# A change to a kernel

A Trainium2 kernel in raw Bass for eight cores. Each change is traced through the code before it is run; then its result is given, and at the end why.

## The inputs

From the reference program:

~~~python
kernel_name = 'mk_prb_d1_jaxref_1024_64761f'
def setup_inputs(seed: int = 0):
    np.random.seed(seed)
    _w = jnp.asarray
    def _L0_attn_setup():
        import jax, jax.numpy as jnp
        import numpy as np
        key = jax.random.key(seed)
        ks = jax.random.split(key, 5)
        B, T, D = (4, 4096, 1024)
        x = jax.random.normal(ks[0], (B, T, D), dtype=jnp.float32)
        Wqkv = jax.random.normal(ks[1], (D, 3 * D), dtype=jnp.float32) * D ** (-0.5)
        bqkv = jax.random.normal(ks[2], (3 * D,), dtype=jnp.float32) * 0.02
        Wout = jax.random.normal(ks[3], (D, D), dtype=jnp.float32) * D ** (-0.5)
        bout = jax.random.normal(ks[4], (D,), dtype=jnp.float32) * 0.02
        return {'x': x, 'Wqkv': Wqkv, 'bqkv': bqkv, 'Wout': Wout, 'bout': bout}
    _L0_attn_in = _L0_attn_setup()
    def _L0_ffn_setup():
        import jax, jax.numpy as jnp
        import numpy as np
        D_IN, D_HID = (1024, 4096)
        def _ternary(key, shape):
            return jax.random.randint(key, shape, -1, 2).astype(jnp.float32)
        def _tlin(x, w, s):
            return jnp.einsum('bsi,oi->bso', x, w) * s
        key = jax.random.key(seed)
        ks = jax.random.split(key, 12)
        inv = lambda fan: 1.0 / np.sqrt(fan).astype(np.float32)
        return {'x': jax.random.normal(ks[0], (4, 2048, D_IN), dtype=jnp.float32), 'w1_w': _ternary(ks[1], (D_HID, D_IN)), 'w1_s': jax.random.uniform(ks[2], (D_HID,), dtype=jnp.float32) * inv(D_IN), 'w2_w': _ternary(ks[3], (D_HID, D_IN)), 'w2_s': jax.random.uniform(ks[4], (D_HID,), dtype=jnp.float32) * inv(D_IN), 'h1_w': _ternary(ks[5], (D_HID, D_HID)), 'h1_s': jax.random.uniform(ks[6], (D_HID,), dtype=jnp.float32) * inv(D_HID), 'h2_w': _ternary(ks[7], (D_HID, D_HID)), 'h2_s': jax.random.uniform(ks[8], (D_HID,), dtype=jnp.float32) * inv(D_HID), 'w3_w': _ternary(ks[9], (D_IN, D_HID)), 'w3_s': jax.random.uniform(ks[10], (D_IN,), dtype=jnp.float32) * inv(D_HID)}
    _L0_ffn_in = _L0_ffn_setup()
    _d = {
        "L0_attn_x": _L0_attn_in["x"],
        "L0_attn_Wqkv": _L0_attn_in["Wqkv"],
        "L0_attn_bqkv": _L0_attn_in["bqkv"],
        "L0_attn_Wout": _L0_attn_in["Wout"],
        "L0_attn_bout": _L0_attn_in["bout"],
        "L0_ffn_w1_w": _L0_ffn_in["w1_w"],
        "L0_ffn_w1_s": _L0_ffn_in["w1_s"],
        "L0_ffn_w2_w": _L0_ffn_in["w2_w"],
        "L0_ffn_w2_s": _L0_ffn_in["w2_s"],
        "L0_ffn_h1_w": _L0_ffn_in["h1_w"],
        "L0_ffn_h1_s": _L0_ffn_in["h1_s"],
        "L0_ffn_h2_w": _L0_ffn_in["h2_w"],
        "L0_ffn_h2_s": _L0_ffn_in["h2_s"],
        "L0_ffn_w3_w": _L0_ffn_in["w3_w"],
        "L0_ffn_w3_s": _L0_ffn_in["w3_s"],
    }
    _x0 = _d["L0_attn_x"]
    _d["L0_attn_x"] = jax.random.normal(jax.random.fold_in(jax.random.key(seed), 1), (4, 4096, 1024), dtype=_x0.dtype)
    del _x0
    return _d
~~~

## The kernel

This version passes the check below. Parts that the changes do not touch are left out, as marked.

~~~python
import numpy as np
import ml_dtypes
import concourse.bass as bass
import concourse.mybir as mybir
from concourse.bass_utils import run_bass_kernel_spmd
from contextlib import ExitStack
F32 = mybir.dt.float32
BF16 = mybir.dt.bfloat16
F16 = mybir.dt.float16
AF = mybir.ActivationFunctionType
ALU = mybir.AluOpType
B, T, D, H = 4, 4096, 1024, 4096
NCORES = 8
TT = 1024
DC = D // 128
HC = H // 128
# ... lines 17 to 22 stand in the diff
OPERAND = [
    {1: 0, 2: 2, 3: 5, 4: 6, 5: 1, 6: 3, 7: 4},
    {1: 7, 2: 9, 3: 10, 4: 3, 5: 8, 6: 0, 7: 1},
# ... lines 26 to 29 left out
NR = 9
class Ring:
# ... lines 32 to 34 left out
    def add(self, key):
        self.at[key] = len(self.items)
        self.items.append(key)
def ring_order():
    ring = Ring()
    for i in range(4):
        for kind in ("k", "q", "v"):
# ... lines 42 to 44 left out
    for t in range(2):
        for u in range(16):
            ring.add(("w1", t, u))
            ring.add(("w2", t, u))
            if t == 0 and u >= WO_FROM:
                ring.add(("wo",) + divmod(u - WO_FROM, 4))
        for g in range(NG):
            for part in ("S1", "A11", "A21", "A22", "A12"):
                ring.add((part, t, g))
# ... lines 54 to 88 stand in the diff
    x_hbm = nc.dram_tensor("x_fm", [D, T], F32, kind="ExternalInput").ap()
    wqkv = nc.dram_tensor("wqkv_t", [12, 128, 2048], F32, kind="ExternalInput").ap()
    wout = nc.dram_tensor("wout_t", [4, 128, 2048], F32, kind="ExternalInput").ap()
    w1 = nc.dram_tensor("w1_t", [16, 128, 2048], F32, kind="ExternalInput").ap()
    w2 = nc.dram_tensor("w2_t", [16, 128, 2048], F32, kind="ExternalInput").ap()
# ... lines 94 to 96 left out
    consts = nc.dram_tensor("consts", [128, 168], F32, kind="ExternalInput").ap()
    ones_h = nc.dram_tensor("ones_bf", [128, 128], BF16, kind="ExternalInput").ap()
# ... lines 99 to 101 left out
    RING = ring_order()
    PLACE, BEFORE = psum_order()
    with ExitStack() as ctx:
        en = ctx.enter_context
        cst = en(nc.sbuf_tensor("cst", [128, 168], F32))
        ones_sb = en(nc.sbuf_tensor("ones_sb", [128, 128], BF16))
        kv_acc = en(nc.sbuf_tensor("kv_acc", [128, 8], F32))
        kvp = en(nc.sbuf_tensor("kvp", [128, 8], F32))
        blk = en(nc.sbuf_tensor("blk", [128, 11 * 8192], F16))
        ring = en(nc.sbuf_tensor("ring", [128, NR * 2048], F16))
        ta = en(nc.sbuf_tensor("ta", [128, 512], F32))
        tb = en(nc.sbuf_tensor("tb", [128, 512], F32))
        tu = en(nc.sbuf_tensor("tu", [128, 512], F32))
        ps = en(nc.psum_tensor("ps", [128, 4096], F32))
        BK, BV, BO, S1C, S2C, H1C, H2C, S3C = 8, 16, 24, 32, 64, 96, 128, 160
        def block(b, lo=0, n=8192):
            return blk[:, b * 8192 + lo:b * 8192 + lo + n]
        def chunk(b, c, n=1):
            return block(b, c * 512, n * 512)
        def f32_at(b, lo, n):
            return block(b, lo // 2, 2 * n).bitcast(F32)
# ... lines 123 to 128 stand in the diff
        rstd_b = f32_at(5, 8192, TT)
        rq_b = f32_at(5, 12288, TT)
        rstdn_b = f32_at(6, 0, TT)
        prod = f32_at(6, 4096, TT)
        qbuf = [block(7), block(8)]
        xn_buf = [block(9), block(10)]
        xo = [f32_at(10, j * 4096, TT) for j in range(4)]
        sil = [ta[:, :].bitcast(F16), tb[:, :].bitcast(F16)]
        pt = [f32_at(1, j * 2048, 512) for j in range(8)]
        ot = [f32_at(3, j * 2048, 512) for j in range(8)]
        quads = blk[:, :].rearrange("p (b c t) -> p b c t", b=11, c=16)
        def rows(buf, c, n=TT):
# ... lines 141 to 156 stand in the diff
        s_save = sem("s_save")
# ... lines 158 to 186 stand in the diff
            t, g = divmod(G, NG)
            layer = 0 if g < 16 else 1 if g < 32 else 2
            return t, layer, g - LAYER_BASE[layer]
# ... lines 190 to 196 left out
            return t * 12 + layer * 4 + q + 1
        def taken(key):
            kind, i, n = key
# ... lines 200 to 210 stand in the diff
                return s_var, i + 1
            if kind == "w1":
                return s_sil, i * HC + n + 1
            if kind == "w2":
                return s_A, i * HC + n + 1
            return s_add, n + 1
# ... lines 217 to 223 stand in the diff
                return s_mm[kind], i * HC + 2 * n + 2
            if kind == "wo":
                return s_wo, i * DC + 2 * n + 2
# ... lines 227 to 230 left out
        count = [0] * NR
        for pos, (kind, _, _) in enumerate(RING.items):
# ... lines 233 to 235 left out
        def landed(eng, key):
            pos = RING.at[key]
            eng.wait_ge(s_w[pos % NR], fills[pos])
            return slot(pos)
        def weight_source(kind, i, n):
            if kind in ("k", "q", "v"):
                return wqkv[{"q": 0, "k": 4, "v": 8}[kind] + n, :, :]
            if kind in ("w1", "w2", "wo"):
                return {"w1": w1, "w2": w2, "wo": wout}[kind][n, :, :]
            quarter = ("A11", "A21", "A22", "A12").index(kind)
            layer, j = where(n)[1:]
            return (h1, h2, w3)[layer][j * 4 + quarter, :, :]
        def pool_program(po):
# ... lines 249 to 254 stand in the diff
                        po.wait_ge(s_S[2], ring_done(pos - NR)[1])
                po.dma_start(out=slot(pos), in_=weight_source(kind, i, n)).then_inc(s_w[pos % NR], 16)
        def out_rows(j, q):
            return j + (4 if q in (21, 22) else 0)
        Y = [(t, j, q) for t in range(2) for j in range(4) for q in (11, 22, 21, 12)]
        Y_AT = {key: n for n, key in enumerate(Y)}
        def y_place(t, j, q):
# ... lines 262 to 279 stand in the diff
                    sp.wait_ge(s_po[n % 4], 16 * (n // 4))
                sp.dma_start(out=xo[n % 4], in_=x_hbm[c * 128:(c + 1) * 128, t * TT:(t + 1) * TT]
# ... lines 282 to 284 left out
            for n in range(2 * DC):
                t, c = divmod(n, DC)
                sp.wait_ge(s_add, n + 1)
# ... lines 288 to 291 left out
            for j in range(4):
                sp.wait_ge(s_po[j], 64)
            def load_part(n):
                t, j, q = Y[n]
                r, col = y_place(t, j, q)
                sp.dma_start(out=pt[n % 8], in_=part_h[r, col]).then_inc(s_pt[n % 8], 16)
            for t in range(2):
                sp.wait_ge(s_P[7], group_of(t, 1, 15) + 1)
                if t == 0:
                    sp.wait_ge(s_P[2], group_of(0, 1, 15) + 1)
                    sp.dma_start(out=xn_buf[0], in_=xn1_h).then_inc(s_load, 16)
                for n in range(16 * t, 16 * t + 8):
                    load_part(n)
                for n in range(16 * t, 16 * t + 16):
                    _, j, q = Y[n]
                    r, col = y_place(t, j, q)
                    sp.wait_ge(s_y[q], t * 4 + j + 1)
                    sp.dma_start(out=out_h[r, col], in_=ot[n % 8]).then_inc(s_ot[n % 8], 16)
                    if n + 8 < 16 * t + 16:
                        load_part(n + 8)
            for j in range(8):
# ... lines 313 to 323 stand in the diff
                    pe.wait_ge(s_y[11], y_count(last))
# ... lines 325 to 373 stand in the diff
                    pe.wait_ge(s_load, 16)
                for u in range(16):
                    a = landed(pe, ("w1", t, u))
                    b = landed(pe, ("w2", t, u))
# ... lines 378 to 388 stand in the diff
                    if t == 0 and u >= WO_FROM:
                        attention_out(*divmod(u - WO_FROM, 4))
            def attention_out(s, u):
# ... lines 392 to 404 stand in the diff
            def product(k, G, w, first):
                t, layer, j = where(G)
                for kc in range(16):
                    if j == 0 and k in (1, 2, 3):
                        quad = {1: 11, 2: 21, 3: 22}[k]
                        if layer > 0:
                            pe.wait_ge(s_g[quad], t * 32 + LAYER_BASE[layer - 1] + kc + 1)
                        else:
                            pe.wait_ge(s_A, t * HC + 2 * kc + (1 if k == 1 else 2))
                    if j == 0 and k >= 4 and kc % 4 == 0:
                        pe.wait_ge(s_T[{4: 4, 5: 1, 6: 2, 7: 3}[k]], t_count(t, layer, kc // 4))
# ... lines 416 to 419 left out
            def finish(G):
                t, _, g = G // NG, 0, G % NG
# ... lines 422 to 426 left out
            def group(G):
# ... lines 428 to 450 left out
                product(2, G, landed(pe, ("A12", t, g)), False)
                pe.wait_ge(s_b, G + 1)
                pe.wait_ge(s_S[3], G + 1)
# ... lines 454 to 502 stand in the diff
                if t == 1:
                    ac.wait_ge(s_y[21], 4)
                    ac.wait_ge(s_y[12], 4)
                for n in range(HC):
                    v = t * HC + n
# ... lines 508 to 514 stand in the diff
                if layer == 2:
                    return
                n = j if q in (11, 12) else j + 16
                col = (H1C, H2C)[layer] + n
                ac.wait_ge(*after)
                if G == 0 and q == 22:
                    for r in range(4):
                        ac.wait_ge(s_po[r], 64)
                ac.activation(chunk(RESULT[layer][q], j), src, AF.Gelu,
                              scale=cst[:, col:col + 1]).then_inc(s_g[q], 1)
# ... lines 525 to 527 left out
            def group(G):
# ... lines 529 to 532 left out
                ac.wait_ge(s_P[1], G + 1)
                if g > 0:
                    if where(G - 1)[1] < 2:
                        ac.wait_ge(s_g[21], result_count(G - 1))
                    else:
                        ac.wait_ge(s_y[21], y_count(G - 1))
                else:
                    ac.wait_ge(s_A, (t + 1) * HC)
                ac.activation(ta[:, :], bank(1, G), AF.Identity).then_inc(s_a, 1)
# ... lines 542 to 598 stand in the diff
                ve.wait_ge(s_tp, j + 1)
                ve.scalar_tensor_tensor(prod, prod, 1.0, rstdn_b, ALU.mult, ALU.mult,
                                        accum_out=kvp[:, oc:oc + 1]).then_inc(s_tm, 1)
                ve.wait_ge(s_tm, j + 1)
                ve.tensor_add(kv_acc[:, oc:oc + 1], kv_acc[:, oc:oc + 1], kvp[:, oc:oc + 1]).then_inc(s_kv, 1)
            def scale_by_norm(s):
                ve.wait_ge(s_rq, s + 1)
                for oc in range(DC):
                    ve.tensor_mul(rows(qbuf[s], oc), rows(qbuf[s], oc), rq_b).then_inc(s_qs, 1)
            def scale_by_kv():
                ve.wait_ge(s_kv, 4 * DC)
                ve.wait_ge(s_qs, 2 * DC)
                for s in range(2):
                    for oc in range(DC):
                        ve.tensor_scalar(rows(qbuf[s], oc), rows(qbuf[s], oc), kv_acc[:, oc:oc + 1], None,
                                         ALU.mult).then_inc(s_qk, 1)
            def t_sum(n, t, layer, q):
                o = OPERAND[layer]
                count = t_count(t, layer, q)
                if n == 1:
                    out, a, b = o[5], o[5], o[1]
                elif n == 2:
                    ve.wait_ge(s_T[1], count)
                    out, a, b = o[6], o[3], o[5]
                elif n == 3:
                    ve.wait_ge(s_T[2], count)
                    out, a, b = o[7], o[6], o[1]
                else:
                    ve.wait_ge(s_T[2], count)
                    out, a, b = o[4], o[2], o[6]
                ve.tensor_tensor(chunk(out, 4 * q, 4), chunk(a, 4 * q, 4), chunk(b, 4 * q, 4),
                                 ALU.subtract).then_inc(s_T[n], 1)
            def gate(t):
# ... lines 632 to 644 stand in the diff
                    if t == 0 and upper and j < 8:
                        key_value(3, j)
# ... lines 647 to 658 left out
            def attention_out(first):
                for n in range(first, first + 2):
# ... lines 661 to 667 stand in the diff
                if layer < 2:
                    return
                n = Y_AT[(t, j, q)]
                col = S3C + out_rows(j, q)
                ve.wait_ge(*after)
# ... lines 673 to 675 left out
                ve.scalar_tensor_tensor(ot[n % 8], sum_ap, cst[:, col:col + 1], pt[n % 8],
                                        ALU.mult, ALU.add).then_inc(s_y[q], 1)
            def rest_22(G):
# ... lines 679 to 685 left out
                ve.tensor_tensor(tu[:, :], bank(7, G), ta[:, :], ALU.add).then_inc(s_u3, 1)
                ve.wait_ge(s_u3, G + 1)
                ve.tensor_tensor(tu[:, :], bank(5, G), tu[:, :], ALU.add).then_inc(s_c22, 1)
                output(G, 22, tu[:, :], (s_c22, G + 1))
            def rest_21_12(G):
                ve.wait_ge(s_P[4], G + 1)
                ve.tensor_tensor(ta[:, :], bank(4, G), ta[:, :], ALU.add).then_inc(s_c21, 1)
                output(G, 21, ta[:, :], (s_c21, G + 1))
                ve.wait_ge(s_P[3], G + 1)
                ve.tensor_tensor(tb[:, :], bank(3, G), tb[:, :], ALU.add).then_inc(s_c12, 1)
                output(G, 12, tb[:, :], (s_c12, G + 1))
            def group(G):
# ... lines 698 to 734 left out
                ve.tensor_tensor(tb[:, :], bank(6, G), ta[:, :], ALU.add).then_inc(s_b, 1)
# ... lines 736 to 743 left out
                ve.tensor_tensor(a12, a12, a11, ALU.subtract).then_inc(s_S[4], 1)
# ... lines 745 to 752 left out
                if g == NG - 1:
                    rest_22(G)
# ... lines 755 to 770 stand in the diff
                    group(t * NG + g)
        with nc.Block() as body:
# ... lines 773 to 778 left out
def _prep_shared(inp):
# ... lines 780 to 783 left out
    def halves(w):
        return w.reshape(2, 16, 128, -1).transpose(1, 0, 2, 3).reshape(w.shape)
# ... lines 786 to 801 left out
    consts = np.zeros((128, 168), np.float32)
# ... lines 803 to 834 left out
~~~

## The check

Each version is built for the chip and then run in the instruction-level simulator with its race detector on. The run must end, and the outputs must be finite and agree with the reference within bounds. A version can fail by a data race, a semaphore race, a deadlock, NaN or inf, wrong values, a read of memory that it has not written, or a refusal by the build. The simulator fills memory that was never written with NaN and refuses most reads of bytes that still belong to an earlier tile.

## Change 1, to the kernel above

~~~diff
--- before.py
+++ after.py
@@ -17,6 +17,9 @@
 EPS = 1e-5
 f32 = np.float32
 TILES = [2, 3, 0, 1]
+PIECES = [(0, 0, 512), (0, 512, 512), (1, 0, 1024), (2, 0, 1024), (3, 0, 1024)]
+QP = (3, 4)
+NORMS = [("k", 0), ("k", 1), ("k", 2), ("k", 3), ("q", 3), ("k", 4), ("q", 4)]
 LAYER_GROUPS = [16, 16, 4]
 LAYER_BASE = [0, 16, 32]
 NG = 36
@@ -54,35 +57,50 @@
     return ring
 def psum_order():
     place, before, last = {}, {}, {}
-    def use(key, p):
-        place[key] = p
-        before[key] = last.get(p)
-        last[p] = key
-    use(("sum", 0, 0), "B")
-    use(("ssq", 0, 0), "C")
-    for i in range(4):
+    def use(key, *banks):
+        place[key] = banks
+        before[key] = []
+        for b in banks:
+            if last.get(b) is not None and last[b] not in before[key]:
+                before[key].append(last[b])
+            last[b] = key
+    def pair(n):
+        return 2 * n, 2 * n + 1
+    def stats(p):
+        half = (p,) if p < 2 else (0, 1)
+        use(("sum", p, 0), *[2 + h for h in half])
+        use(("ssq", p, 0), *[4 + h for h in half])
+    stats(0)
+    for p, (_, lo, n) in enumerate(PIECES):
+        half = (p,) if p < 2 else (0, 1)
         for oc in range(DC):
-            use(("k", i, oc), "DC"[oc % 2])
-        use(("kn", i, 0), "A")
-        if i < 3:
-            use(("sum", i + 1, 0), "B")
-            use(("ssq", i + 1, 0), "C")
-        if i >= 2:
-            for oc in range(DC):
-                use(("q", i, oc), "DBC"[oc % 3])
-            use(("qn", i, 0), "A")
+            if p < 2:
+                use(("k", p, oc), (6, 7, 0, 1)[oc % 4])
+            else:
+                use(("k", p, oc), *pair((3, 0)[oc % 2]))
+            if p < 4 and oc == (3 if p == 0 else 1):
+                stats(p + 1)
+        use(("kn", p, 0), *[4 + h for h in half])
         for oc in range(DC):
-            use(("v", i, oc), "DBCA"[oc % 4])
+            if p in QP:
+                use(("q", p, oc), *pair((3, 0, 1)[oc % 3]))
+        if p in QP:
+            use(("qn", p, 0), 2, 3)
+        for oc in range(DC):
+            if p < 2:
+                use(("v", p, oc), (6, 7, 0, 1)[oc % 4])
+            else:
+                use(("v", p, oc), *pair((3, 0, 2 if p in QP else 1)[oc % 3]))
     for t in range(2):
         for n in range(HC):
-            use(("w1", t, n), "BCDA"[(2 * n) % 4])
-            use(("w2", t, n), "BCDA"[(2 * n + 1) % 4])
+            use(("w1", t, n), *pair((1, 2, 3, 0)[(2 * n) % 4]))
+            use(("w2", t, n), *pair((1, 2, 3, 0)[(2 * n + 1) % 4]))
             if t == 0 and n % 2 and n // 2 >= WO_FROM:
                 m = n - 1 - 2 * WO_FROM
-                use(("wo", 0, m), "BCDA"[m % 4])
-                use(("wo", 0, m + 1), "BCDA"[(m + 1) % 4])
-        use(("st", t, 0), "A")
-        use(("st", t, 1), "B")
+                use(("wo", 0, m), *pair((1, 2, 3, 0)[m % 4]))
+                use(("wo", 0, m + 1), *pair((1, 2, 3, 0)[(m + 1) % 4]))
+        use(("st", t, 0), 0, 1)
+        use(("st", t, 1), 2, 3)
     return place, before
 def build_program():
     nc = bass.Bass("TRN2", target_bir_lowering=False, dynamic_dma_scratch_size=4096)
@@ -123,6 +141,10 @@
         xs = [blk[:, j * 2048:(j + 1) * 2048].bitcast(F32) for j in range(10)]
         xb = [block(2, 4096 + j * 1024, 1024).bitcast(BF16) for j in range(2)]
         sq = [block(2, 6144 + j * 1024, 1024).bitcast(BF16) for j in range(2)]
+        sq_odd = [block(6, 4096 + j * 1024, 1024).bitcast(BF16) for j in range(2)]
+        kp = [block(6, 6144 + j * 1024, 1024).bitcast(BF16) for j in range(2)]
+        kp += [ta[:, :].bitcast(BF16), tb[:, :].bitcast(BF16)]
+        kp_odd = tu[:, :].bitcast(BF16)
         kbuf, vbuf = block(3), block(4)
         tmp_f = f32_at(5, 0, TT)
         u_b = f32_at(5, 4096, TT)
@@ -141,16 +163,24 @@
             return buf[:, c * n:(c + 1) * n]
         def slot(pos, n=2048):
             return ring[:, (pos % NR) * 2048:(pos % NR) * 2048 + n]
-        def wide(p, h=None):
-            base = "ABCD".index(p) * 1024
-            return ps[:, base:base + 1024] if h is None else ps[:, base + h * 512:base + (h + 1) * 512]
+        def area(key):
+            banks = PLACE[key]
+            return ps[:, banks[0] * 512:(banks[-1] + 1) * 512]
+        def halves(key):
+            return [ps[:, b * 512:(b + 1) * 512] for b in PLACE[key]]
+        def seg(ap, p):
+            _, lo, n = PIECES[p]
+            return ap[:, lo:lo + n]
+        def steps(ap, p):
+            _, lo, n = PIECES[p]
+            return [ap[:, c:c + 512] for c in range(lo, lo + n, 512)]
         def bank(k, G):
             n = {1: 0, 2: 0, 6: 1, 7: 1, 4: 1}.get(k, 2 + G % 2)
             return ps[:, n * 512:(n + 1) * 512]
         def sem(name):
             return en(nc.semaphore(name))
-        s_ini = sem("s_ini")
-        s_x = [sem(f"s_x{j}") for j in range(10)]
+        s_ini, s_one = sem("s_ini"), sem("s_one")
+        s_x = [sem(f"s_x{j}") for j in range(14)]
         s_w = [sem(f"s_w{j}") for j in range(NR)]
         s_xo = [sem(f"s_xo{j}") for j in range(4)]
         s_po = [sem(f"s_po{j}") for j in range(4)]
@@ -158,29 +188,40 @@
         s_load = sem("s_load")
         s_pt = [sem(f"s_pt{j}") for j in range(8)]
         s_ot = [sem(f"s_ot{j}") for j in range(8)]
-        s_sum, s_nrm, s_wo = sem("s_sum"), sem("s_nrm"), sem("s_wo")
+        s_sum, s_ssq, s_nrm, s_wo = sem("s_sum"), sem("s_ssq"), sem("s_nrm"), sem("s_wo")
         s_mm = {kind: sem("s_mm_" + kind) for kind in ("k", "q", "v", "w1", "w2")}
         s_P = {k: sem(f"s_P{k}") for k in range(1, 8)}
         s_take = {kind: sem("s_take_" + kind) for kind in ("k", "q", "v")}
-        s_sq, s_u2, s_ln, s_rstd = sem("s_sq"), sem("s_u2"), sem("s_ln"), sem("s_rstd")
+        s_sqx, s_sqk = sem("s_sqx"), sem("s_sqk")
+        s_u2, s_ln, s_rstd = sem("s_u2"), sem("s_ln"), sem("s_rstd")
         s_kln, s_rk, s_qln, s_rq = sem("s_kln"), sem("s_rk"), sem("s_qln"), sem("s_rq")
         s_sil, s_a = sem("s_sil"), sem("s_a")
         s_g = {q: sem(f"s_g{q}") for q in (11, 12, 21, 22)}
         s_set, s_xb, s_mean, s_var, s_ub = sem("s_set"), sem("s_xb"), sem("s_mean"), sem("s_var"), sem("s_ub")
+        s_sqp, s_kp = sem("s_sqp"), sem("s_kp")
         s_na, s_xn, s_tp, s_tm, s_kv = sem("s_na"), sem("s_xn"), sem("s_tp"), sem("s_tm"), sem("s_kv")
         s_qs, s_qk, s_A, s_add = sem("s_qs"), sem("s_qk"), sem("s_A"), sem("s_add")
         s_S = {n: sem(f"s_S{n}") for n in range(1, 5)}
         s_T = {n: sem(f"s_T{n}") for n in range(1, 5)}
         s_b, s_u3, s_c22, s_c21, s_c12 = sem("s_b"), sem("s_u3"), sem("s_c22"), sem("s_c21"), sem("s_c12")
         s_y = {q: sem(f"s_y{q}") for q in (11, 12, 21, 22)}
-        SQ = {}
-        for c in range(DC):
-            SQ[("x", 0, c)] = len(SQ)
-        for i in range(4):
-            for kind, j in (("k", i), ("x", i + 1), ("q", i)):
-                if (kind == "x" and j < 4) or (kind == "q" and i >= 2) or kind == "k":
-                    for c in range(DC):
-                        SQ[(kind, j, c)] = len(SQ)
+        X_FILL = {}
+        count = [0] * 10
+        for p in range(5):
+            for c in range(DC):
+                if p < 2:
+                    X_FILL[(p, c)] = (c - c % 2 if p else 10 + c // 2), 16
+                    count[c] = 16 * (c % 2 == 0)
+                else:
+                    j = ((p - 1) * DC + c) % 10
+                    count[j] += 16
+                    X_FILL[(p, c)] = j, count[j]
+        def x_slot(p, c):
+            return xs[(PIECES[p][0] * DC + c) % 10]
+        def x_landed(eng, p, c):
+            j, value = X_FILL[(p, c)]
+            eng.wait_ge(s_x[j], value)
+            return seg(x_slot(p, c), p)
         def group_of(t, layer, j):
             return t * NG + LAYER_BASE[layer] + j
         def where(G):
@@ -200,11 +241,11 @@
             if kind in ("k", "v"):
                 return s_take[kind], i * DC + n + 1
             if kind == "q":
-                return s_take["q"], (i - 2) * DC + n + 1
+                return s_take["q"], (i - 3) * DC + n + 1
             if kind == "kn":
                 return s_kln, i + 1
             if kind == "qn":
-                return s_qln, i - 1
+                return s_qln, i - 2
             if kind == "sum":
                 return s_mean, i + 1
             if kind == "ssq":
@@ -217,7 +258,7 @@
         def ring_done(pos):
             kind, i, n = RING.items[pos]
             if kind in ("k", "v"):
-                return s_mm[kind], i * DC + 2 * n + 2
+                return s_mm[kind], (i + 1) * DC + 2 * n + 2
             if kind == "q":
                 return s_mm["q"], (i - 2) * DC + 2 * n + 2
             if kind in ("w1", "w2"):
@@ -249,6 +290,10 @@
             for pos, (kind, i, n) in enumerate(RING.items):
                 if kind == "S1":
                     continue
+                if pos == 0:
+                    po.wait_ge(s_x[11], 16)
+                if pos == 2:
+                    po.wait_ge(s_x[4], 16)
                 if pos >= NR:
                     po.wait_ge(*ring_done(pos - NR))
                     if RING.items[pos - NR][0] == "S1":
@@ -262,18 +307,29 @@
             r, col = out_rows(j, q), t * TT + (512 if q in (12, 22) else 0)
             return slice(r * 128, (r + 1) * 128), slice(col, col + 512)
         def sp_program(sp):
-            sp.dma_start(out=cst[:, :], in_=consts).then_inc(s_ini, 16)
-            sp.dma_start(out=ones_sb[:, :], in_=ones_h).then_inc(s_ini, 16)
-            for n in range(4 * DC):
-                i, c = divmod(n, DC)
-                if n >= 10:
-                    sp.wait_ge(s_xn, n - 9)
-                sp.dma_start(out=xs[n % 10], in_=x_hbm[c * 128:(c + 1) * 128, TILES[i] * TT:(TILES[i] + 1) * TT]
-                             ).then_inc(s_x[n % 10], 16)
-            sp.wait_ge(s_xn, 4 * DC)
+            sp.dma_start(out=ones_sb[:, :], in_=ones_h).then_inc(s_one, 16)
+            for p in range(2):
+                if p == 1:
+                    sp.dma_start(out=cst[:, :], in_=consts).then_inc(s_ini, 16)
+                    sp.wait_ge(s_x[12], 16)
+                t0 = TILES[0] * TT + p * 512
+                for c in range(0, DC, 2):
+                    sp.dma_start(out=blk[:, c * 2048:(c + 2) * 2048].bitcast(F32).rearrange("p (c t) -> p c t", c=2)
+                                 [:, :, p * 512:(p + 1) * 512],
+                                 in_=x_hbm[c * 128:(c + 2) * 128, t0:t0 + 512].rearrange("(c p) t -> p c t", c=2)
+                                 ).then_inc(s_x[X_FILL[(p, c)][0]], 16)
+            for p in range(2, 5):
+                i = PIECES[p][0]
+                for c in range(DC):
+                    n = i * DC + c
+                    if n >= 10:
+                        sp.wait_ge(s_xn, n - 9 + DC)
+                    sp.dma_start(out=xs[n % 10], in_=x_hbm[c * 128:(c + 1) * 128, TILES[i] * TT:(TILES[i] + 1) * TT]
+                                 ).then_inc(s_x[n % 10], 16)
+            sp.wait_ge(s_xn, 5 * DC)
             sp.dma_start(out=xn1_h, in_=xn_buf[1]).then_inc(s_save, 16)
             sp.wait_ge(s_save, 16)
-            sp.wait_ge(s_mm["v"], 4 * DC)
+            sp.wait_ge(s_mm["v"], 5 * DC)
             def load_x(n):
                 t, c = divmod(n, DC)
                 if n >= 4:
@@ -313,11 +369,11 @@
                 sp.wait_ge(s_ot[j], 64)
         def pe_program(pe):
             def room(key):
-                if BEFORE[key] is not None:
-                    if BEFORE[key][0] == "st":
-                        products_taken(BEFORE[key])
+                for old in BEFORE[key]:
+                    if old[0] == "st":
+                        products_taken(old)
                     else:
-                        pe.wait_ge(*taken(BEFORE[key]))
+                        pe.wait_ge(*taken(old))
             def products_taken(key):
                 last = group_of(key[1], 2, 3)
                 if key[2] == 0:
@@ -325,49 +381,53 @@
                     pe.wait_ge(s_c21, last + 1)
                 else:
                     pe.wait_ge(s_c12, last + 1)
-            def norm_mm(p, key, first, last):
-                n = SQ[key]
-                pe.wait_ge(s_sq, n + 1)
-                for h in range(2):
-                    m = pe.matmul(wide(p, h), ones_sb[:, :], sq[n % 2][:, h * 512:(h + 1) * 512],
-                                  start=first, stop=last)
+            def stat_pair(p, j):
+                J = p * 4 + j
+                if j == 0:
+                    room(("sum", p, 0))
+                    room(("ssq", p, 0))
+                pe.wait_ge(s_xb, J + 1)
+                for out, src in zip(halves(("sum", p, 0)), steps(xb[J % 2], p)):
+                    m = pe.matmul(out, ones_sb[:, :], src, start=(j == 0), stop=(j == 3))
+                m.then_inc(s_sum, 1)
+                pe.wait_ge(s_sqp, J + 1)
+                for out, src in zip(halves(("ssq", p, 0)), steps(sq[J % 2], p)):
+                    m = pe.matmul(out, ones_sb[:, :], src, start=(j == 0), stop=(j == 3))
+                m.then_inc(s_ssq, 1)
+            def norm_pair(kind, p, j):
+                key = (kind + "n", p, 0)
+                if j == 0:
+                    room(key)
+                J = NORMS.index((kind, p)) * 4 + j
+                pe.wait_ge(s_kp, J + 1)
+                for out, src in zip(halves(key), steps(kp[j], p)):
+                    m = pe.matmul(out, ones_sb[:, :], src, start=(j == 0), stop=(j == 3))
                 m.then_inc(s_nrm, 1)
-            def stats(i):
-                room(("sum", i, 0))
-                room(("ssq", i, 0))
-                for c in range(DC + 2):
-                    if c >= 2:
-                        norm_mm("C", ("x", i, c - 2), c == 2, c == DC + 1)
-                    if c < DC:
-                        k = i * DC + c
-                        pe.wait_ge(s_xb, k + 1)
-                        for h in range(2):
-                            m = pe.matmul(wide("B", h), ones_sb[:, :], xb[k % 2][:, h * 512:(h + 1) * 512],
-                                          start=(c == 0), stop=(c == DC - 1))
-                        m.then_inc(s_sum, 1)
-            def proj(kind, i, normed):
-                xn = xn_buf[i % 2]
-                if normed:
-                    room((kind + "n", i, 0))
-                for u in range(4):
-                    w = landed(pe, (kind, i, u))
-                    for jo in range(2):
-                        oc = 2 * u + jo
-                        p = PLACE[(kind, i, oc)]
-                        room((kind, i, oc))
-                        for kc in range(DC):
-                            if oc == 0 and kind == "k":
-                                pe.wait_ge(s_xn, i * DC + kc + 1)
-                            for h in range(2):
-                                m = pe.matmul(wide(p, h), w[:, kc * 256 + jo * 128:kc * 256 + (jo + 1) * 128],
-                                              rows(xn, kc)[:, h * 512:(h + 1) * 512],
-                                              start=(kc == 0), stop=(kc == DC - 1))
-                        m.then_inc(s_mm[kind], 1)
-                        if normed and oc >= 2:
-                            norm_mm("A", (kind, i, oc - 2), oc == 2, False)
-                if normed:
-                    norm_mm("A", (kind, i, DC - 2), False, False)
-                    norm_mm("A", (kind, i, DC - 1), False, True)
+            def out_tile(kind, p, oc):
+                i = PIECES[p][0]
+                w = landed(pe, (kind, i, oc // 2))
+                room((kind, p, oc))
+                for kc in range(DC):
+                    if oc == 0 and kind == "k":
+                        pe.wait_ge(s_xn, p * DC + kc + 1)
+                    lo = kc * 256 + oc % 2 * 128
+                    for out, src in zip(halves((kind, p, oc)), steps(rows(xn_buf[i % 2], kc), p)):
+                        m = pe.matmul(out, w[:, lo:lo + 128], src, start=(kc == 0), stop=(kc == DC - 1))
+                m.then_inc(s_mm[kind], 1)
+            def first_tiles():
+                for oc in range(4):
+                    room(("k", 0, oc))
+                w = [landed(pe, ("k", 0, oc // 2)) for oc in range(4)]
+                for kc in range(DC):
+                    if kc in (3, 5, 7):
+                        stat_pair(1, kc // 2 - 1)
+                    pe.wait_ge(s_xn, kc + 1)
+                    for oc in range(4):
+                        lo = kc * 256 + oc % 2 * 128
+                        m = pe.matmul(halves(("k", 0, oc))[0], w[oc][:, lo:lo + 128],
+                                      steps(rows(xn_buf[0], kc), 0)[0], start=(kc == 0), stop=(kc == DC - 1))
+                        if kc == DC - 1:
+                            m.then_inc(s_mm["k"], 1)
             def hidden1(t):
                 xn = xn_buf[0]
                 if t == 1:
@@ -378,11 +438,11 @@
                     for jo in range(2):
                         n = 2 * u + jo
                         for kind, w in (("w1", a), ("w2", b)):
-                            p = PLACE[(kind, t, n)]
+                            p = halves((kind, t, n))
                             room((kind, t, n))
                             for kc in range(DC):
                                 for h in range(2):
-                                    m = pe.matmul(wide(p, h), w[:, kc * 256 + jo * 128:kc * 256 + (jo + 1) * 128],
+                                    m = pe.matmul(p[h], w[:, kc * 256 + jo * 128:kc * 256 + (jo + 1) * 128],
                                                   rows(xn, kc)[:, h * 512:(h + 1) * 512],
                                                   start=(kc == 0), stop=(kc == DC - 1))
                             m.then_inc(s_mm[kind], 1)
@@ -392,13 +452,13 @@
                 w = landed(pe, ("wo", s, u))
                 for jo in range(2):
                     n = s * DC + 2 * u + jo
-                    p = PLACE[("wo", 0, n)]
+                    p = halves(("wo", 0, n))
                     room(("wo", 0, n))
                     for kc in range(DC):
                         if u == 0 and jo == 0:
                             pe.wait_ge(s_qk, s * DC + kc + 1)
                         for h in range(2):
-                            m = pe.matmul(wide(p, h), w[:, kc * 256 + jo * 128:kc * 256 + (jo + 1) * 128],
+                            m = pe.matmul(p[h], w[:, kc * 256 + jo * 128:kc * 256 + (jo + 1) * 128],
                                           rows(qbuf[s], kc)[:, h * 512:(h + 1) * 512],
                                           start=(kc == 0), stop=(kc == DC - 1))
                     m.then_inc(s_wo, 1)
@@ -454,49 +514,82 @@
                 product(7, G, slot(RING.at[("A21", t, g)]), False)
                 if g == NG - 1:
                     finish(G)
-            pe.wait_ge(s_ini, 32)
-            stats(0)
-            for i in range(4):
-                proj("k", i, True)
-                if i < 3:
-                    stats(i + 1)
-                if i >= 2:
-                    proj("q", i, True)
-                proj("v", i, False)
+            pe.wait_ge(s_one, 16)
+            for j in range(4):
+                stat_pair(0, j)
+            first_tiles()
+            stat_pair(1, 3)
+            for oc in range(4, DC):
+                out_tile("k", 0, oc)
+            for oc in range(DC):
+                out_tile("v", 0, oc)
+                if oc >= 4:
+                    norm_pair("k", 0, oc - 4)
+            for p in range(1, 5):
+                for oc in range(DC):
+                    out_tile("k", p, oc)
+                    if p < 4 and oc % 2:
+                        stat_pair(p + 1, oc // 2)
+                normed = "k"
+                if p in QP:
+                    for oc in range(DC):
+                        out_tile("q", p, oc)
+                        if oc < 4:
+                            norm_pair("k", p, oc)
+                    normed = "q"
+                for oc in range(DC):
+                    out_tile("v", p, oc)
+                    if oc < 4:
+                        norm_pair(normed, p, oc)
             for t in range(2):
                 hidden1(t)
                 for g in range(NG):
                     group(t * NG + g)
         def act_program(ac):
-            def square(key, src_ap, after):
-                n = SQ[key]
-                ac.wait_ge(*after)
-                if n >= 2:
-                    ac.wait_ge(s_nrm, n - 1)
-                ac.activation(sq[n % 2], src_ap, AF.Square).then_inc(s_sq, 1)
-            def stats(i):
-                for c in range(DC):
-                    k = i * DC + c
-                    square(("x", i, c), xb[k % 2], (s_xb, k + 1))
-                ac.wait_ge(s_mean, i + 1)
-                ac.activation(u_b, tmp_f, AF.Square).then_inc(s_u2, 1)
-                ac.wait_ge(s_var, i + 1)
-                ac.activation(rstd_b, rstd_b, AF.Ln, bias=f32(EPS)).then_inc(s_ln, 1)
-                ac.wait_ge(s_ln, i + 1)
-                ac.activation(rstd_b, rstd_b, AF.Exp, scale=f32(-0.5)).then_inc(s_rstd, 1)
-            def take(kind, i, dst, bias0):
-                for oc in range(DC):
-                    value = (i - 2 if kind == "q" else i) * DC + oc + 1
-                    if kind in ("k", "v") and i > 0:
-                        ac.wait_ge(s_tp, (i - 1) * DC + oc + 1)
-                    ac.wait_ge(s_mm[kind], value)
-                    ac.activation(rows(dst, oc), wide(PLACE[(kind, i, oc)]), AF.Identity,
-                                  bias=cst[:, bias0 + oc:bias0 + oc + 1]).then_inc(s_take[kind], 1)
-                    if kind != "v":
-                        square((kind, i, oc), rows(dst, oc), (s_take[kind], value))
-            def inverse_norm(key, dst, s_mid, s_out, value):
-                ac.wait_ge(s_nrm, SQ[key] + 1)
-                ac.activation(dst, wide("A"), AF.Ln).then_inc(s_mid, 1)
+            def square_x(p, c):
+                J = p * 4 + c // 2
+                src = x_landed(ac, p, c)
+                if c % 2 == 0 and J >= 2:
+                    ac.wait_ge(s_ssq, J - 1)
+                out = sq_odd[J % 2] if c % 2 else sq[J % 2]
+                ac.activation(seg(out, p), src, AF.Square).then_inc(s_sqx, 1)
+            def rstd(p):
+                mean, r, u = seg(tmp_f, p), seg(rstd_b, p), seg(u_b, p)
+                ac.wait_ge(s_mean, p + 1)
+                ac.activation(u, mean, AF.Square).then_inc(s_u2, 1)
+                ac.wait_ge(s_var, p + 1)
+                ac.activation(r, r, AF.Ln, bias=f32(EPS)).then_inc(s_ln, 1)
+                ac.wait_ge(s_ln, p + 1)
+                ac.activation(r, r, AF.Exp, scale=f32(-0.5)).then_inc(s_rstd, 1)
+            def take(kind, p, oc):
+                i = PIECES[p][0]
+                dst, bias0, value = {"k": (kbuf, BK, p * DC + oc + 1), "v": (vbuf, BV, p * DC + oc + 1),
+                                     "q": (qbuf[i - 2], 0, (p - 3) * DC + oc + 1)}[kind]
+                dst = seg(rows(dst, oc), p)
+                if kind != "q" and i > 0:
+                    ac.wait_ge(s_tp, (i - 1) * DC + oc + 1)
+                ac.wait_ge(s_mm[kind], value)
+                ac.activation(dst, area((kind, p, oc)), AF.Identity,
+                              bias=cst[:, bias0 + oc:bias0 + oc + 1]).then_inc(s_take[kind], 1)
+                if kind == "v":
+                    return
+                n, j = NORMS.index((kind, p)), oc // 2
+                if oc % 2 == 0 and n > 0:
+                    ac.wait_ge(s_nrm, n * 4 + j - 3)
+                if oc % 2 and n * 4 + j > 0:
+                    ac.wait_ge(s_kp, n * 4 + j)
+                ac.wait_ge(s_take[kind], value)
+                ac.activation(seg(kp_odd if oc % 2 else kp[j], p), dst, AF.Square).then_inc(s_sqk, 1)
+            def inverse_norm(kind, p):
+                dst, s_mid, s_out, value = {"k": (rstdn_b, s_kln, s_rk, p + 1),
+                                            "q": (rq_b, s_qln, s_rq, p - 2)}[kind]
+                dst = seg(dst, p)
+                if kind == "k" and p > 1:
+                    ac.wait_ge(s_kv, PIECES[p][0] * DC)
+                if kind == "q" and p > 3:
+                    ac.wait_ge(s_qs, DC)
+                ac.wait_ge(s_nrm, NORMS.index((kind, p)) * 4 + 4)
+                ac.activation(dst, area((kind + "n", p, 0)), AF.Ln).then_inc(s_mid, 1)
                 ac.wait_ge(s_mid, value)
                 ac.activation(dst, dst, AF.Exp, scale=f32(-0.5)).then_inc(s_out, 1)
             def gate(t):
@@ -508,7 +601,7 @@
                     ac.wait_ge(s_mm["w1"], v + 1)
                     if n > 1:
                         ac.wait_ge(s_A, v - 1)
-                    ac.activation(sil[n % 2], wide(PLACE[("w1", t, n)]), AF.Silu,
+                    ac.activation(sil[n % 2], area(("w1", t, n)), AF.Silu,
                                   scale=cst[:, S1C + n:S1C + n + 1]).then_inc(s_sil, 1)
             def results(G, q, src, after):
                 t, layer, j = where(G)
@@ -542,57 +635,84 @@
                 if g > 0:
                     results(G - 1, 12, tb[:, :], (s_c12, G))
                 results(G, 11, bank(1, G), (s_P[2], G + 1))
-            ac.wait_ge(s_ini, 32)
-            stats(0)
-            for i in range(4):
-                take("k", i, kbuf, BK)
-                if i > 0:
-                    ac.wait_ge(s_kv, i * DC)
-                inverse_norm(("k", i, DC - 1), rstdn_b, s_kln, s_rk, i + 1)
-                if i < 3:
-                    stats(i + 1)
-                if i >= 2:
-                    take("q", i, qbuf[i - 2], 0)
-                    if i == 3:
-                        ac.wait_ge(s_qs, DC)
-                    inverse_norm(("q", i, DC - 1), rq_b, s_qln, s_rq, i - 1)
-                take("v", i, vbuf, BV)
+            for c in range(DC):
+                square_x(0, c)
+            rstd(0)
+            for c in range(DC):
+                square_x(1, c)
+            ac.wait_ge(s_ini, 16)
+            for oc in range(DC):
+                if oc == 3:
+                    rstd(1)
+                take("k", 0, oc)
+            for oc in range(DC):
+                take("v", 0, oc)
+            inverse_norm("k", 0)
+            for p in range(1, 5):
+                for oc in range(DC):
+                    take("k", p, oc)
+                    if p < 4:
+                        square_x(p + 1, oc)
+                if p < 4:
+                    rstd(p + 1)
+                normed = "k"
+                if p in QP:
+                    for oc in range(DC):
+                        take("q", p, oc)
+                        if oc == 4:
+                            inverse_norm("k", p)
+                    normed = "q"
+                for oc in range(DC):
+                    take("v", p, oc)
+                    if oc == 4:
+                        inverse_norm(normed, p)
             for t in range(2):
                 gate(t)
                 for g in range(NG):
                     group(t * NG + g)
         def dve_program(ve):
-            def stats(i):
-                for c in range(DC):
-                    k = i * DC + c
-                    ve.wait_ge(s_x[k % 10], 16 * (k // 10 + 1))
-                    if k >= 2:
-                        ve.wait_ge(s_sum, k - 1)
-                        ve.wait_ge(s_sq, SQ[("x",) + divmod(k - 2, DC)] + 1)
-                    ve.tensor_copy(xb[k % 2], xs[k % 10]).then_inc(s_xb, 1)
-                ve.wait_ge(s_nrm, SQ[("x", i, DC - 1)] + 1)
-                if i:
-                    ve.wait_ge(s_xn, i * DC)
-                ve.tensor_scalar(tmp_f, wide("B"), float(1.0 / D), None, ALU.mult).then_inc(s_mean, 1)
-                ve.wait_ge(s_u2, i + 1)
-                ve.scalar_tensor_tensor(rstd_b, wide("C"), float(1.0 / D), u_b,
+            def stat_pair(p, j):
+                J = p * 4 + j
+                a = x_landed(ve, p, 2 * j)
+                b = x_landed(ve, p, 2 * j + 1)
+                if J >= 2:
+                    ve.wait_ge(s_sum, J - 1)
+                ve.tensor_tensor(seg(xb[J % 2], p), a, b, ALU.add).then_inc(s_xb, 1)
+                ve.wait_ge(s_sqx, p * DC + 2 * j + 2)
+                ve.tensor_tensor(seg(sq[J % 2], p), seg(sq[J % 2], p), seg(sq_odd[J % 2], p),
+                                 ALU.add).then_inc(s_sqp, 1)
+            def norm_pair(kind, p, j):
+                n = NORMS.index((kind, p))
+                ve.wait_ge(s_sqk, n * DC + 2 * j + 2)
+                ve.tensor_tensor(seg(kp[j], p), seg(kp[j], p), seg(kp_odd, p), ALU.add).then_inc(s_kp, 1)
+            def rstd(p):
+                mean, r, u = seg(tmp_f, p), seg(rstd_b, p), seg(u_b, p)
+                ve.wait_ge(s_sum, p * 4 + 4)
+                if p:
+                    ve.wait_ge(s_xn, p * DC)
+                ve.tensor_scalar(mean, area(("sum", p, 0)), float(1.0 / D), None, ALU.mult).then_inc(s_mean, 1)
+                ve.wait_ge(s_ssq, p * 4 + 4)
+                ve.wait_ge(s_u2, p + 1)
+                ve.scalar_tensor_tensor(r, area(("ssq", p, 0)), float(1.0 / D), u,
                                         ALU.mult, ALU.subtract).then_inc(s_var, 1)
-                ve.wait_ge(s_rstd, i + 1)
-                ve.tensor_mul(u_b, tmp_f, rstd_b).then_inc(s_ub, 1)
-                ve.wait_ge(s_ub, i + 1)
-                if i >= 2:
-                    ve.wait_ge(s_mm["v"], (i - 1) * DC)
-                for c in range(DC):
-                    k = i * DC + c
-                    ve.tensor_mul(xs[k % 10], xs[k % 10], rstd_b).then_inc(s_na, 1)
-                    ve.wait_ge(s_na, k + 1)
-                    ve.tensor_tensor(rows(xn_buf[i % 2], c), xs[k % 10], u_b, ALU.subtract).then_inc(s_xn, 1)
+                ve.wait_ge(s_rstd, p + 1)
+                ve.tensor_mul(u, mean, r).then_inc(s_ub, 1)
+                ve.wait_ge(s_ub, p + 1)
+                if p >= 3:
+                    ve.wait_ge(s_mm["v"], (p - 1) * DC)
+            def normalise(p, c):
+                k = p * DC + c
+                a = seg(x_slot(p, c), p)
+                ve.tensor_mul(a, a, seg(rstd_b, p)).then_inc(s_na, 1)
+                ve.wait_ge(s_na, k + 1)
+                ve.tensor_tensor(seg(rows(xn_buf[PIECES[p][0] % 2], c), p), a, seg(u_b, p),
+                                 ALU.subtract).then_inc(s_xn, 1)
             def key_value(i, oc):
                 j = i * DC + oc
                 if oc == 0:
-                    ve.wait_ge(s_rk, i + 1)
-                ve.wait_ge(s_take["k"], j + 1)
-                ve.wait_ge(s_take["v"], j + 1)
+                    ve.wait_ge(s_rk, i + 2)
+                ve.wait_ge(s_take["k"], j + 1 + DC)
+                ve.wait_ge(s_take["v"], j + 1 + DC)
                 if j:
                     ve.wait_ge(s_tm, j)
                 ve.tensor_mul(prod, rows(kbuf, oc), rows(vbuf, oc)).then_inc(s_tp, 1)
@@ -632,13 +752,12 @@
                 for n in range(HC):
                     v = t * HC + n
                     j, upper = divmod(n, 2)
-                    p = PLACE[("w2", t, n)]
                     ve.wait_ge(s_mm["w2"], v + 1)
                     ve.wait_ge(s_sil, v + 1)
                     o = OPERAND[0]
                     two = (o[2], o[3]) if upper else (o[1], o[5])
                     ve.scalar_tensor_tensor(quads[:, two[0]:two[1] + 1:two[1] - two[0], j, :],
-                                            wide(p).rearrange("p (h t) -> p h t", h=2),
+                                            area(("w2", t, n)).rearrange("p (h t) -> p h t", h=2),
                                             cst[:, S2C + n:S2C + n + 1],
                                             sil[n % 2].rearrange("p (h t) -> p h t", h=2),
                                             ALU.mult, ALU.mult).then_inc(s_A, 1)
@@ -661,7 +780,7 @@
                     ve.wait_ge(s_wo, n + 1)
                     ve.wait_ge(s_xo[n % 4], 16 * (n // 4 + 1))
                     c = n % DC
-                    ve.scalar_tensor_tensor(xo[n % 4], wide(PLACE[("wo", 0, n)]), cst[:, BO + c:BO + c + 1],
+                    ve.scalar_tensor_tensor(xo[n % 4], area(("wo", 0, n)), cst[:, BO + c:BO + c + 1],
                                             xo[n % 4], ALU.add, ALU.add).then_inc(s_add, 1)
             def output(G, q, sum_ap, after):
                 t, layer, j = where(G)
@@ -755,16 +874,36 @@
                     rest_21_12(G)
             ve.memset(kv_acc[:, :], 0.0).then_inc(s_set, 1)
             ve.wait_ge(s_set, 1)
-            ve.wait_ge(s_ini, 32)
-            stats(0)
-            for i in range(4):
-                if i < 3:
-                    stats(i + 1)
-                if i >= 2:
-                    scale_by_norm(i - 2)
-                if i < 3:
-                    for oc in range(DC):
-                        key_value(i, oc)
+            for j in range(4):
+                stat_pair(0, j)
+            rstd(0)
+            for c in range(DC):
+                normalise(0, c)
+                if c % 2:
+                    stat_pair(1, c // 2)
+            rstd(1)
+            for c in range(DC):
+                normalise(1, c)
+                if c % 2:
+                    norm_pair("k", 0, c // 2)
+            for p in range(1, 5):
+                for oc in range(DC):
+                    if p > 1:
+                        key_value(p - 2, oc)
+                    if oc % 2:
+                        if p < 4:
+                            stat_pair(p + 1, oc // 2)
+                        norm_pair("k", p, oc // 2)
+                if p < 4:
+                    rstd(p + 1)
+                for c in range(DC):
+                    if p < 4:
+                        normalise(p + 1, c)
+                    if p in QP and c % 2:
+                        norm_pair("q", p, c // 2)
+                if p in QP:
+                    scale_by_norm(p - 3)
+            ve.wait_ge(s_ini, 16)
             for t in range(2):
                 gate(t)
                 for g in range(NG):
~~~

### Trace

1. The hunks, in order.
 - Constants: PIECES splits tile 0 into two 512-column halves; QP and NORMS are added.
 - `psum_order`: a place is now a tuple of banks and BEFORE is a list.
 - Buffers: sq_odd and kp[0..1] in block 6, kp[2..3] in ta/tb, kp_odd in tu.
 - Helpers and semaphores: area, halves, seg and steps replace wide; s_one, s_ssq, s_sqx, s_sqk, s_sqp, s_kp and 14 s_x are declared; X_FILL is added.
 - taken/ring_done: new offsets.
 - Pool: two waits on s_x. SP: half-tile loads.
 - PE, ACT, DVE: pairwise sums, new order for the front part; key_value counts.
 - wo, gate, hidden1: renamed accessors only.

2. Buffers. xs fills blk elements 0..20479, which is blocks 0, 1 and block 2 up to 4096. xb is block 2 4096..6143, sq 6144..8191. In block 6, `f32_at` takes bytes: rstdn_b is elements 0..2047 and prod 2048..4095. sq_odd is 4096..6143 and kp 6144..8191, so nothing overlaps. ta, tb and tu hold 512 F32, which is 1024 BF16. No SBUF is added.

3. X loads. For p=0, c=0,2,4,6, one DMA fills a half of slots c and c+1 and raises s_x[10..13]. p=1 raises s_x[0,2,4,6]. X_FILL gives (0,c) the value 16 on 10+c//2, (1,c) 16 on c-c%2. For p=2 the slots are 8,9,0..5: s_x[8] expects 16, s_x[0] 32, s_x[1] 16. Does refill n=10 hit slot 0 too early? It waits `n - 9 + DC` = 9, which is normalise(1,0). n=18 waits 17, normalise(2,0), slot 8. n=31 waits 30, normalise(3,5), slot 1, which held n=21. ACT also reads xs, but DVE's in-place normalise follows `s_sqx, p * DC + 2 * j + 2` for all pairs, so ACT's reads are done.

4. Pool's `s_x[4], 16` at pos 2: could the second fill of s_x[4] (n=14) meet it? n=14 needs s_xn 13, and DVE had already waited s_x[4]≥16 in stat_pair(1,2). The first DMA alone therefore completes the value before the second is issued. Pool may pass late, but not on partial counts; that leaves only a small doubt over how a detector views it.

5. Weight ring. k0 now serves p=0 and p=1. `ring_done` for k, i=0, n=0 is 10: eight tiles of p=0 and two of p=1. i=1 gives 18, p=2. v is alike; q of i=2 gives 2, p=3. PE order is k0,v0,k0,v0,k1,v1,k2,q2,v2,k3,q3,v3, which needs at most 8 slots for tile 0 out of 9.

6. Start-up cycle? DVE does stat_pair(0,0..3); ACT squares pair J≥2 after s_ssq J-1, which PE issues per pair. rstd(0) follows. DVE then does normalise(0,0),(0,1), stat_pair(1,0), and so on. DVE stat_pair(1,2), J=6, needs s_sum 5: PE's stat_pair(1,0) sits at kc=3, after s_xn 3 only. PE at kc=5 needs xb 6, made after normalise(0,3). At kc=7 it needs xb 7, made after normalise(0,5). stat_pair(1,3) needs s_sum 6, from kc=5. No cycle. ACT squares (1,6) need s_ssq 6, also from kc=5.

7. ACT then takes k(0,0..2), calls rstd(1), and takes oc=3, whose odd square waits s_kp 1. DVE gives s_kp 1 after rstd(1) and normalise(1,0),(1,1). rstd(1) needs s_sum 8 from PE's stat_pair(1,3), which stands before out_tile k(0,4). That closes.

8. PSUM by bank. p=0: sum 2, ssq 4, k in 6,7,0,1, sum(1) 3, ssq(1) 5; kn(0) in 4 after s_var 1. stats(2) takes 2,3 and 4,5: BEFORE holds sum 0, sum 1, kn 0, ssq 1. kn(0) is released by s_kln 1, which ACT issues before p=1. kn(1) in 5 waits ssq(2), s_var 3. v(2,2) in 2,3 waits sum(3). p=3: kn(3) in 4,5 waits ssq(4); q(3,2) in 2,3 waits sum(4); qn in 2,3 waits q(3,5); v(3,2) in 4,5 waits kn(3), issued at ACT's q oc=4. w1(0,0) in 2,3 waits qn(4), s_qln 2. The Trainium skill states that `first_mm` clears written bits over a whole 2 KiB bank; every open group here owns its banks, so interleaving stat pairs with k tiles clears nothing else.

9. kp reuse. An even square into kp[j] waits s_nrm `n * 4 + j - 3`, the previous norm's pair j. For q of p=3, n=4, j=0, that is 13, from PE's norm_pair(k,3,0) after q(3,0). An odd square into kp_odd waits s_kp `n * 4 + j`, the previous add. For oc=3 of k p=1 it is 5; DVE makes it after stat_pair(2,0), whose squares (2,0),(2,1) come earlier on ACT. For q p=3 oc=3 it is 17, made after normalise(4,1), which needs rstd(4), issued before q on ACT. The order of NORMS matches all three engines.

10. xb and sq reuse: DVE writes xb[J%2] after s_sum J-1, meaning pair J-2 has been read; ACT waits s_ssq J-1 before sq and sq_odd. sq_odd's reader is the DVE add before that matmul.

11. rstd reuse: s_xn p*DC precedes the mean; ACT's write of u follows s_mean. xn_buf: p=3 waits s_mm v 16, p=4 waits 24, the last readers of that buffer. The p=1 half of xn_buf[0] is disjoint from the p=0 half.

12. key_value(0,oc) waits s_rk 2, s_take 9+oc, both halves. key_value(3,7) waits 40. ACT's take of p=2 waits s_tp oc+1, and DVE runs key_value(0,oc) in the same p=2 loop without needing k(2). rstdn is rewritten at p=2 after s_kv 8, p=3 after 16, p=4 after 24. rq_b at p=4 waits s_qs 8. The last scale needs s_rq 2, ACT's v oc=4 of p=4. No circle.

13. Hand-over: Silu writes ta/tb after s_mm w1, behind PE's last norm reads. cst: ACT waits s_ini before takes, DVE before gate. SP's save waits s_xn 40; xo loads over block 10 wait s_mm v 40.

14. Numerics and legality: pair sums rounded to BF16 feed sums over 1024 terms in FP32, a relative effect far below one percent. The added tensor_tensor ops have SBUF inputs from partition 0, one quadrant. About 115 semaphores fit in the 256 on the core, of which some are reserved.

15. Nothing found fails. The riskiest new access is the single kp_odd in tu, closed by `ac.wait_ge(s_kp, n * 4 + j)`; the remaining doubt is Pool's extra wait on the reused s_x[4]. The forecast is a pass.

Verdict before the run: it passes the check (chance of passing: 82 in 100).

### Result

The version passed the check. It also gave the right result on a Trainium2 chip.

## Why change 1 passed

A near version failed with a semaphore race:

~~~text
SemaphoreRace: PE (I-281) waits for semaphore $100 s_ini >= 16, which can be met by SP (I-46) (incremented it to 16) and also by SP (I-51) (incremented it to 32): on hardware the wait may pass after either.
~~~

From that version to this one (the hunks that bear on the fault; 7 others are left out):

~~~diff
--- before.py
+++ after.py
@@ -182,6 +180,6 @@
         def sem(name):
             return en(nc.semaphore(name))
-        s_ini = sem("s_ini")
-        s_x = [sem(f"s_x{j}") for j in range(10)]
+        s_ini, s_one = sem("s_ini"), sem("s_one")
+        s_x = [sem(f"s_x{j}") for j in range(14)]
         s_w = [sem(f"s_w{j}") for j in range(NR)]
         s_xo = [sem(f"s_xo{j}") for j in range(4)]
@@ -213,6 +211,6 @@
             for c in range(DC):
                 if p < 2:
-                    X_FILL[(p, c)] = c - c % 2, 16 * (p + 1)
-                    count[c] = 32 * (c % 2 == 0)
+                    X_FILL[(p, c)] = (c - c % 2 if p else 10 + c // 2), 16
+                    count[c] = 16 * (c % 2 == 0)
                 else:
                     j = ((p - 1) * DC + c) % 10
@@ -294,7 +292,7 @@
                     continue
                 if pos == 0:
-                    po.wait_ge(s_x[2], 16)
+                    po.wait_ge(s_x[11], 16)
                 if pos == 2:
-                    po.wait_ge(s_x[4], 32)
+                    po.wait_ge(s_x[4], 16)
                 if pos >= NR:
                     po.wait_ge(*ring_done(pos - NR))
@@ -310,9 +308,9 @@
             return slice(r * 128, (r + 1) * 128), slice(col, col + 512)
         def sp_program(sp):
-            sp.dma_start(out=ones_sb[:, :], in_=ones_h).then_inc(s_ini, 16)
+            sp.dma_start(out=ones_sb[:, :], in_=ones_h).then_inc(s_one, 16)
             for p in range(2):
                 if p == 1:
                     sp.dma_start(out=cst[:, :], in_=consts).then_inc(s_ini, 16)
-                    sp.wait_ge(s_x[4], 16)
+                    sp.wait_ge(s_x[12], 16)
                 t0 = TILES[0] * TT + p * 512
                 for c in range(0, DC, 2):
@@ -320,5 +318,5 @@
                                  [:, :, p * 512:(p + 1) * 512],
                                  in_=x_hbm[c * 128:(c + 2) * 128, t0:t0 + 512].rearrange("(c p) t -> p c t", c=2)
-                                 ).then_inc(s_x[c], 16)
+                                 ).then_inc(s_x[X_FILL[(p, c)][0]], 16)
             for p in range(2, 5):
                 i = PIECES[p][0]
@@ -515,14 +515,11 @@
                 if g == NG - 1:
                     finish(G)
-            pe.wait_ge(s_ini, 16)
+            pe.wait_ge(s_one, 16)
             for j in range(4):
                 stat_pair(0, j)
             first_tiles()
-            stat_pair(1, 0)
-            stat_pair(1, 1)
+            stat_pair(1, 3)
             for oc in range(4, DC):
                 out_tile("k", 0, oc)
-                if oc < 6:
-                    stat_pair(1, oc - 2)
             for oc in range(DC):
                 out_tile("v", 0, oc)
~~~

The change gives each DMA whose arrival something waits on a count that only it can complete. The place easiest to break was the start. `ones_sb` and `cst` are loaded by separate SP DMAs, and PE needs only the first.

In the near version both DMAs raised `s_ini`, and PE ran `pe.wait_ge(s_ini, 16)`. The message says that wait can be met by SP I-46 (to 16) and I-51 (to 32). In the printed lines the two DMAs that raise `s_ini` are the loads of `ones_sb` and `cst`, with the four first-half x loads issued between them, which fits I-46 and I-51. No SP wait stands between the two: the wait on `s_x[4]` comes after the `cst` load is issued.

The rule is in the message, and the Trainium skill's DMA page agrees: two DMAs in flight on one semaphore can fill a count before the first has landed, so PE could read `ones_sb` early. Now `.then_inc(s_one, 16)` and `pe.wait_ge(s_one, 16)` pair alone, and `s_ini` has one increment.

The kernel before the change also put both loads on `s_ini`, but every wait shown asked for 32, the full total.

Pool's first wait is now on `s_x[11]`, which has one fill.

The trace in hindsight. The forecast was right. Steps 3 to 13 close the slots, banks and square buffers by named waits, and their values recount. Step 4 was the closest to the near version's fault: it asked whether one count could be met by two fills, and rightly found that the second fill of `s_x[4]` is issued only after DVE has seen the first. Step 13 named the `s_ini` waits but not the split from `s_one`, so the start's real protection went unsaid. The pass settles the doubt about the detector's view of `s_x[4]`. Step 12's "without needing k(2)" holds for the waits inside `key_value` only: from oc=2 on, `key_value(0, oc)` stands behind `norm_pair("k", 2, 0)` on DVE, which needs the squares of k(2,0) and k(2,1). From this DVE loop those takes need only `s_tp` 1 and 2, which DVE has raised by then, so there is still no circle. Step 5 rests partly on the left-out lines of `ring_order`; the accuracy remark in step 14 is an estimate.

To carry over. When a change lets an engine wait for only the first of several DMAs that raise one semaphore, check that no later DMA in flight can supply that count; a wait for the full total, a separate semaphore, or issuing the later DMA only after the first has been seen to land makes it safe.
